# A change to a kernel

A Trainium2 kernel in raw Bass. Each change is traced through the code before it is run; then its result is given, and at the end why.

## The inputs

From the reference program:

~~~python
kernel_name = 'mk_audio_tower_d1_tok_audfeat512_r4_ba0586'
~~~

The reference program's inputs, by name, type and shape:

~~~text
x: float32 [16, 8008, 1]
L0_tok_W: float32 [128, 64]
L0_tok_pos_embed: float32 [1, 250, 128]
L0_attn_A: float32 [2, 128, 16]
L0_attn_D_skip: float32 [2, 128]
L0_attn_WB: float32 [2, 128, 16]
L0_attn_bB: float32 [2, 16]
L0_attn_WC: float32 [2, 128, 16]
L0_attn_bC: float32 [2, 16]
L0_attn_Wdt: float32 [2, 128, 128]
L0_attn_bdt: float32 [2, 128]
L0_attn_Wlin: float32 [2, 128, 128]
L0_attn_blin: float32 [2, 128]
L0_attn_Wdec: float32 [128, 128]
L0_attn_bdec: float32 [128]
L0_ffn_Wr: float32 [128, 8]
L0_ffn_br: float32 [8]
L0_ffn_W1: float32 [8, 128, 512]
L0_ffn_b1: float32 [8, 512]
L0_ffn_W2: float32 [8, 512, 128]
L0_ffn_b2: float32 [8, 128]
~~~

## The kernel

This version passes the check below. Parts that the changes do not touch are left out, as marked.

~~~python
import numpy as np
import concourse.bass as bass
from concourse import mybir
from contextlib import ExitStack
SEQS, LENGTH, CHANNELS, STATES, LAYERS = 16, 249, 128, 16, 2
PATCH, STRIDE = 64, 32
EXPERTS, HIDDEN, TOP = 8, 512, 2
PER_TILE = 2
TOK = PER_TILE * LENGTH
TILES = SEQS // PER_TILE
TOKENS = SEQS * LENGTH
SLOTS = TILES * LAYERS
GROUPS = CHANNELS // (128 // STATES)
GCH = CHANNELS // GROUPS
BANK = 512
CHUNK = 125
CHUNKS = 4
# ... lines 18 to 21 left out
BLOCKS = (TOKENS * TOP) // 128 + EXPERTS
# ... lines 23 to 29 left out
def audio_tower(nc, x_rows, w_tok, pos, a_cols, w_dt, w_b, w_c, w_lin, w_dec, vecs, w_r, b_r, w_up, w_down,
# ... lines 31 to 34 left out
    ALU, ACT, AX = mybir.AluOpType, mybir.ActivationFunctionType, mybir.AxisListType
    with ExitStack() as ctx:
        def sb(name, shape, dt=f32):
            return ctx.enter_context(nc.sbuf_tensor(name, shape, dt))
        def sem(name):
            return ctx.enter_context(nc.semaphore(name))
        rows = sb("rows", [PATCH, SEQS, LENGTH])
        wtok = sb("wtok", [PATCH, CHANNELS])
        pos2 = sb("pos2", [128, PER_TILE, LENGTH])
        acol = sb("acol", [128, LAYERS, GROUPS])
        wdt = sb("wdt", [128, LAYERS, 128])
        wb16 = sb("wb16", [128, LAYERS, STATES])
        wc16 = sb("wc16", [128, LAYERS, STATES])
        wb = sb("wb", [128, LAYERS, STATES, GCH])
        wc = sb("wc", [128, LAYERS, STATES, GCH])
        wlin = sb("wlin", [128, LAYERS, 128])
        wdec = sb("wdec", [128, 128])
        NV = 14
        vec = sb("vec", [128, NV])
        bdt, bbr, bcr, dsk, bln = (lambda l, k=k: vec[:, 2 * k + l:2 * k + l + 1] for k in range(5))
        bdec, epsc, zero, one = (vec[:, 10 + k:11 + k] for k in range(4))
        spread_in = sb("spread_in", [128, 8, 128])
        spreadr = sb("spreadr", [128, 8, 128], f32r)
        gath = sb("gath", [128, 4, 32])
        mean_w = sb("mean_w", [128, 128])
        ident = sb("ident", [128, 128])
        wr = sb("wr", [128, EXPERTS])
# ... lines 62 to 65 left out
        before_in = sb("before_in", [CHUNK, CHUNK])
        beforeb = sb("beforeb", [CHUNK, CHUNK], bf16)
# ... lines 68 to 76 left out
        hT = sb("hT", [128, TILES * TOK])
        Y = [sb(f"Y{l}", [128, TOK]) for l in range(LAYERS)]
# ... lines 79 to 86 left out
        cen_w = sb("cen_w", [128, 128])
        dskip = sb("dskip", [128, LAYERS, 128])
        act_y = sb("act_y", [128, TOK])
        lin1 = sb("lin1", [128, TOK])
# ... lines 91 to 93 left out
        dx = sb("dx", [128, TOK])
        dt_hi, dt_lo, dx_hi, dx_lo = (sb(n, [128, TOK], f32r) for n in ("dt_hi", "dt_lo", "dx_hi", "dx_lo"))
        cen = sb("cen", [128, TOK])
        sq = sb("sq", [128, TOK])
        rstd = sb("rstd", [128, TOK])
        h_s = sb("h_s", [128, CHUNKS * CHUNK])
        rcen = sb("rcen", [128, TOK])
        rsq = sb("rsq", [128, TOK])
        rrstd = sb("rrstd", [128, TOK])
        xn = sb("xn", [128, CHUNKS * CHUNK])
# ... lines 104 to 111 left out
        taken = sb("taken", E3, bf16)
        fill = sb("fill", [128, EXPERTS])
# ... lines 114 to 119 left out
        htok = sb("htok", [CHUNK, TILES, CHUNKS * CHANNELS])
# ... lines 121 to 124 left out
        tab = sb("tab", [128, 3])
        table = sb("table", [1, 2, BLOCKS], i32)
# ... lines 127 to 130 left out
        def lay(store, at, n, parts=128):
# ... lines 132 to 138 left out
        psum = ctx.enter_context(nc.psum_tensor("psum", [128, 8 * BANK], f32))
        def bank(k, n=TOK, p=128):
            return psum[0:p, k * BANK:k * BANK + n]
        def up_out(b, f):
            at = (2 * b + f // 2) * BANK + 128 * (f % 2)
# ... lines 144 to 149 stand in the diff
        hc_done, nsum_done = sem("hc_done"), sem("nsum_done")
        diag_done, abs_done, zexp_done, zlog_done = (sem(n) for n in ("diag_done", "abs_done", "zexp_done", "zlog_done"))
        relu_done, lin_done, linb_done = sem("relu_done"), sem("lin_done"), sem("linb_done")
        dec_done, resid_done = sem("dec_done"), sem("resid_done")
        tok_done, h_done, cenm_done, cen_done = sem("tok_done"), sem("h_done"), sem("cenm_done"), sem("cen_done")
        sq_done, var_done, ln_done, rstd_done, y0_done = (sem(n) for n in ("sq_done", "var_done", "ln_done", "rstd_done", "y0_done"))
        wdt_done, z_done, dt_done, dx_done = (sem(n) for n in ("wdt_done", "z_done", "dt_done", "dx_done"))
        hi_done, dtlo_done, dxlo_done, s_in = sem("hi_done"), sem("dtlo_done"), sem("dxlo_done"), sem("s_in")
        wb_done, b_ready, wc_done, c_ready = (sem(n) for n in ("wb_done", "b_ready", "wc_done", "c_ready"))
# ... lines 159 to 162 left out
        r_filled = sem("r_filled")
        r_pick, r_sum, r_moved = (sem("r_" + n) for n in ("pick", "sum", "moved"))
        scattered, spare_in, pad_set, padded = (sem(n) for n in ("scattered", "spare_in", "pad_set", "padded"))
        t_step, t_cols, t_rows, t_ready = (sem(n) for n in ("t_step", "t_cols", "t_rows", "t_ready"))
# ... lines 167 to 171 left out
        yb_in = [sem(f"yb_in{b}") for b in range(4)]
        half_sum, summed = sem("half_sum"), sem("summed")
        out_done = sem("out_done")
# ... lines 175 to 197 stand in the diff
            return (i % 4) * 4 + i // 4
        def scatter_half(h, layer):
            return 1 - parity_of(h, layer)
        def tile_of(tensor, t):
# ... lines 202 to 229 stand in the diff
            sp.dma_start(down_all[:], w_down).then_inc(moe_in, 16)
            sp.wait_ge(pad_set, 2)
            for k in range(BLOCKS - FEWEST):
# ... lines 233 to 236 left out
            def place_split(x, par):
                first_hi, second_hi, lo_x = ((2 * x + 1, 2 * x + 2, x + 1) if isinstance(x, int) else
                                             (sp.snap(2 * x + 1), sp.snap(2 * x + 2), sp.snap(x + 1)))
                for n, (S, hi, lo, lo_done) in enumerate(((S_dt, dt_hi, dt_lo, dtlo_done), (S_dx, dx_hi, dx_lo, dxlo_done))):
                    sp.wait_ge(hi_done, (first_hi, second_hi)[n])
                    sp.dma_start(S[par][0:64, 0, :].bitcast(f32), hi[0:64, :].bitcast(f32)).then_inc(s_in, 16)
                    sp.dma_start(S[par][64:128, 1, :].bitcast(f32), hi[64:128, :].bitcast(f32)).then_inc(s_in, 16)
                    sp.wait_ge(lo_done, lo_x)
# ... lines 245 to 251 stand in the diff
            sp.wait_ge(pad_set, 3)
            for e in range(EXPERTS):
                end = sp.value_load(ends[0:1, e:e + 1], min_val=0, max_val=SPARE - 128)
# ... lines 255 to 286 left out
        def _(pool):
# ... lines 288 to 295 left out
            def scatter(t, j, k):
                if j == 0 and k == 0:
# ... lines 298 to 300 left out
                    if not isinstance(t, int):
                        nc.gpsimd.tensor_tensor(held[:], ident[0:1, 0:1], ident[0:1, 0:1], ALU.mult)
# ... lines 303 to 310 stand in the diff
                    pool.wait_ge(scan_done, 16 * h + i + 1)
                    if not (early(h, 1) and i < 8):
                        pool.wait_ge(nsum_done, 4 * h + i // 4 - 1)
                    nc.gpsimd.tensor_tensor(hc[i % 8][:], state[i % 4][:], C[par][:], ALU.mult).then_inc(hc_done, 1)
                    if project and i == at["dt_lo"]:
                        low_dt(project[0])
                    if route[2] is not None and i in at["scatters"]:
                        scatter(route[2], scatter_half(h, layer), at["scatters"].index(i))
# ... lines 319 to 341 left out
                for b in range(2):
                    store_rows(b, turns[b], turns[b + 1], nth)
# ... lines 344 to 350 stand in the diff
                    act.wait_ge(dt_done, x)
                nc.scalar.activation(zpre[:], bank(PRE), ACT.Identity, bias=bdt(layer)).then_inc(z_done, 1)
            def z_abs(x):
                act.wait_ge(z_done, x + 1)
                nc.scalar.activation(zexp[:], zpre[:], ACT.Abs).then_inc(abs_done, 1)
            def z_exp(x):
                act.wait_ge(abs_done, x + 1)
                nc.scalar.activation(zexp[:], zexp[:], ACT.Exp, scale=-1.0).then_inc(zexp_done, 1)
            def z_log(x):
                act.wait_ge(zexp_done, x + 1)
                nc.scalar.activation(zexp[:], zexp[:], ACT.Ln, bias=one).then_inc(zlog_done, 1)
            def b_rows(x, par, layer):
                act.wait_ge(wb_done, x + 1)
                if not early(x, 2):
                    act.wait_ge(b_done, 16 * (x - 1))
                nc.scalar.activation(B[par][:], bank(PRE), ACT.Identity, bias=bbr(layer)).then_inc(b_ready, 1)
            def c_rows(x, par, layer):
                act.wait_ge(wc_done, x + 1)
                if not early(x, 2):
                    act.wait_ge(hc_done, 16 * (x - 1))
                nc.scalar.activation(C[par][:], bank(PRE), ACT.Identity, bias=bcr(layer)).then_inc(c_ready, 1)
            def high_dt(x):
                act.wait_ge(dt_done, x + 1)
                if not early(x, 1):
                    act.wait_ge(s_in, 128 * x)
                if not early(x, 2):
                    act.wait_ge(exp_done, 16 * (x - 1))
                    act.wait_ge(b_done, 16 * (x - 1))
                nc.scalar.copy(dt_hi[:], dt[:]).then_inc(hi_done, 1)
# ... lines 380 to 413 stand in the diff
                    act.wait_ge(r_xn, t)
                nc.scalar.copy(rcen[:], bank(k)).then_inc(r_cen, 1)
# ... lines 416 to 418 left out
            def route_log(t, k=POST):
                act.wait_ge(r_var, t + 1)
                nc.scalar.activation(rrstd[:], bank(k), ACT.Ln, bias=epsc).then_inc(r_ln, 1)
            def route_rstd(t):
                act.wait_ge(r_ln, t + 1)
                nc.scalar.activation(rrstd[:], rrstd[:], ACT.Exp, scale=-0.5).then_inc(r_rstd, 1)
# ... lines 425 to 457 stand in the diff
                    if not (early(h, 1) and i < 4):
                        act.wait_ge(scan_done, 16 * h + i - 3)
# ... lines 460 to 497 left out
                    if project:
# ... lines 499 to 511 left out
                        if i == at["dt_hi"]:
                            high_dt(x)
# ... lines 514 to 534 stand in the diff
            def relus(b, n):
                act.wait_ge(up_done, n)
                for f in (0, 1):
                    ins = nc.scalar.activation(hid[b][:, f, :], up_out(b, f), ACT.Relu,
                                               bias=up_w[b][:, HIDDEN + f:HIDDEN + f + 1])
# ... lines 540 to 564 left out
            with act.Fori(0, TILES) as t:
# ... lines 566 to 570 left out
                act.dma_start(tile[:, 3 * CHUNK:TOK, :].rearrange("a p d -> p (a d)"),
                              yb[0:CHUNK_TOK[3], bass.ds(t, 1), 0, 3, :].rearrange("p t d -> p (t d)")).then_inc(out_done, 16)
# ... lines 573 to 579 stand in the diff
            nc.vector.memset(padding[:, CHANNELS:ROW].bitcast(i32), NOWHERE).then_inc(pad_set, 1)
# ... lines 581 to 590 stand in the diff
                for wide, narrow in ((wb, wb16), (wc, wc16)):
                    nc.vector.tensor_copy(wide[:, l, :, :],
                                          narrow[:, l, :].unsqueeze(2).to_broadcast([128, STATES, GCH])).then_inc(consts, 1)
            def normal(t, h):
# ... lines 595 to 616 left out
            def route_norm(t):
                dve.wait_ge(r_rstd, t + 1)
# ... lines 619 to 632 stand in the diff
                elif n == 2:
                    nv.tensor_tensor(prob[:], prob[:], over_experts(small_k[:]), ALU.subtract).then_inc(r_shift, 1)
# ... lines 635 to 658 left out
                elif n == 18:
                    if not early(t, 1):
                        dve.wait_ge(r_prefix, t)
# ... lines 662 to 671 stand in the diff
                elif n == 21:
                    dve.wait_ge(r_pick, t + 1)
                    for choice in range(TOP):
                        ins = nv.tensor_reduce(seat_f[:, choice, :], (pick, same)[choice][:], AX.X, ALU.add)
# ... lines 676 to 689 left out
            STEPS = 18
            normal(0, None)
# ... lines 692 to 699 stand in the diff
                    nc.vector.tensor_tensor(bank(DX + i % 3), bank(DX + i % 3), B[par][:], ALU.mult).then_inc(b_done, 1)
                def chain(ops, t, i, half):
                    for n, where in ops.items():
                        if where == i + half / 2:
                            route_op(t, n)
                dve.wait_ge(b_ready, h + 1)
                drive(0)
                for i in range(GROUPS):
                    if i + 1 < GROUPS:
                        drive(i + 1)
                    if route[1] is not None:
                        chain(at["r_chain"], route[1], i, 0)
                    if route[3] is not None:
                        chain(at["r_seat_chain"], route[3], i, 0)
                    dve.wait_ge(exp_done, 16 * h + i + 1)
                    dve.wait_ge(b_done, 16 * h + i + 1)
                    if not (early(h, 1) and i < 4):
                        dve.wait_ge(hc_done, 16 * h + i - 3)
                    nc.vector.tensor_tensor_scan(state[i % 4][:], decay[i % 4][:].rearrange("p b t -> p (b t)"),
                                                 bank(DX + i % 3), 0.0, ALU.mult, ALU.add).then_inc(scan_done, 1)
                    if embed is not None and i == at["normal"]:
                        normal(embed, h)
                    if project:
                        x, l, _ = project
                        if i == at["dt"]:
                            step(x)
                        if i == at["dx"]:
                            step_times_y(x, l)
                        if i == at["dx_lo"]:
                            low_dx(x)
                    if route[1] is not None:
                        if i == at["r_xn"]:
                            route_norm(route[1])
                        chain(at["r_chain"], route[1], i, 1)
                    if route[3] is not None:
# ... lines 735 to 748 stand in the diff
                ins.then_inc(t_step, 1)
# ... lines 750 to 767 left out
            link(nc.vector.tensor_tensor(tab[:, 2:3], tab[:, 2:3], spare, ALU.mult))
            link(nc.vector.tensor_tensor(tab[:, 0:1], tab[:, 0:1], tab[:, 2:3], ALU.add))
# ... lines 770 to 776 stand in the diff
                nc.vector.tensor_copy(down_w[b][:], down_all[:, bass.ds(e, 1), :].rearrange("p e n -> p (e n)")).then_inc(down_copied, 1)
# ... lines 778 to 780 left out
            def relus(b, n):
                dve.wait_ge(up_done, n)
                for f in (2, 3):
                    ins = nc.vector.tensor_scalar(hid[b][:, f, :], up_out(b, f),
# ... lines 785 to 817 left out
            def combine(t, fetched, q):
                dve.wait_ge(yb_in[q], fetched)
                for choice in range(TOP):
                    if choice:
                        dve.wait_ge(half_sum, t + 1)
                    for k in range(CHUNKS):
# ... lines 824 to 826 left out
                        ins = nc.vector.scalar_tensor_tensor(
# ... lines 828 to 831 left out
            with dve.Fori(0, TILES // 4) as j:
                for q in range(4):
# ... lines 834 to 855 stand in the diff
                if layer == 0:
                    pe.wait_ge(y0_done, ready)
                else:
                    pe.wait_ge(linb_done, ready)
                if not early(x, 1):
                    pe.wait_ge(c_ready, x)
                if embed is not None:
                    pe.wait_ge(ln_done, embed + 1)
                nc.tensor.matmul(bank(PRE), wdt[:, layer, :], Y[layer][:], start=True, stop=True).then_inc(wdt_done, 1)
# ... lines 865 to 868 left out
            def project_c(x, layer):
# ... lines 870 to 886 stand in the diff
                for quad in range(4):
                    ins = nc.tensor.matmul(psum[32 * quad:32 * quad + 32, NSUM * BANK:NSUM * BANK + TOK],
                                           dskip[:, layer, 32 * quad:32 * quad + 32], Y[layer][:], start=True, stop=False)
                ins.then_inc(diag_done, 1)
            def sum_states(h, k):
                pe.wait_ge(hc_done, 16 * h + 4 * k + 4)
                for i in range(4 * k, 4 * k + 4):
                    quad = group(i) // 4
# ... lines 895 to 946 stand in the diff
                    g = group(i)
                    if not (early(h, 1) and i < 2):
# ... lines 949 to 957 left out
                    if i == at["diag"]:
                        skip_term(h, layer)
# ... lines 960 to 966 stand in the diff
                        sum_states(h, i // 4 - 1)
# ... lines 968 to 985 stand in the diff
                            variance(embed)
# ... lines 987 to 1018 stand in the diff
                pe.wait_ge(xg_in[q], 16 * nth)
                nc.tensor.transpose(bank(6 + q % 2, 128), xg[q][:, 0:CHANNELS], ident[:]).then_inc(turned, 1)
            def up(b, m):
                pe.wait_ge(xT_ready, m + 1)
                pe.wait_ge(up_copied, m + 1)
                for f in range(FCH):
                    ins = nc.tensor.matmul(up_out(b, f),
# ... lines 1026 to 1057 left out
    at = lambda n: g["L0_attn_" + n]
# ... lines 1059 to 1063 left out
    spread = np.zeros((128, 8, 128), np.float32)
    gather = np.zeros((128, 4, 32), np.float32)
# ... lines 1066 to 1069 left out
    before = np.triu(np.ones((CHUNK, CHUNK), np.float32), 1)
# ... lines 1071 to 1100 left out
~~~

## The check

Each version is built for the chip and then run in the instruction-level simulator with its race detector on. The run must end, and the outputs must be finite and agree with the reference within bounds. A version can fail by a data race, a semaphore race, a deadlock, NaN or inf, wrong values, a read of memory that it has not written, or a refusal by the build. The simulator fills memory that was never written with NaN and refuses most reads of bytes that still belong to an earlier tile.

## Change 1, to the kernel above

~~~diff
--- before.py
+++ after.py
@@ -144,6 +144,7 @@
             return psum[:, at:at + 128]
         DT, DX, NSUM, POST, PRE = 0, 2, 5, 6, 7
         param_in, tok_in, moe_in = sem("param_in"), sem("tok_in"), sem("moe_in")
+        embed_in, centre_set = sem("embed_in"), sem("centre_set")
         consts = sem("consts")
         rep_dt, rep_dx = sem("rep_dt"), sem("rep_dx")
         exp_done, b_done, scan_done = sem("exp_done"), sem("b_done"), sem("scan_done")
@@ -175,23 +176,23 @@
         block = ctx.enter_context(nc.Block())
         def run_slots(engine, slot):
             def pair(t, a, b, c):
-                slot(2 * t - 1, layer=0, after=(t - 2, 1), project=(2 * t, 1, 2 * t - 2), late=False, embed=t + 1 if a else None,
+                slot(2 * t - 1, layer=0, after=(t - 2, 1), project=(2 * t, 1, 2 * t - 2), embed=t + 1 if a else None,
                      route=(t - 2, None, t - 3 if b else None, t - 3 if b else None))
                 if c:
-                    slot(2 * t, layer=1, after=(t, 0), project=(2 * t + 1, 0, t + 2), late=False, embed=None,
+                    slot(2 * t, layer=1, after=(t, 0), project=(2 * t + 1, 0, t + 2), embed=None,
                          route=(None, t - 2, t - 3 if b else None, None))
-            slot(0, layer=0, after=None, project=(1, 0, 2), late=True, embed=1)
-            slot(1, layer=0, after=(0, 0), project=(2, 1, 1), late=True, embed=2)
-            slot(2, layer=1, after=(1, 0), project=(3, 0, 3), late=False, embed=None)
+            slot(0, layer=0, after=None, project=(1, 0, 2), embed=1)
+            slot(1, layer=0, after=(0, 0), project=(2, 1, 1), embed=2)
+            slot(2, layer=1, after=(1, 0), project=(3, 0, 3), embed=None)
             pair(2, True, False, True)
             with engine.Fori(3, TILES - 1) as t:
                 pair(t, True, True, True)
             pair(TILES - 1, False, True, False)
             h = 2 * TILES - 2
-            slot(h, layer=1, after=(TILES - 1, 0), project=(h + 1, 1, h), late=True, embed=None,
+            slot(h, layer=1, after=(TILES - 1, 0), project=(h + 1, 1, h), embed=None,
                  route=(None, TILES - 3, TILES - 4, None))
-            slot(h + 1, layer=1, after=(TILES - 2, 1), project=None, late=False, embed=None,
-                 route=(TILES - 2, None, TILES - 3, TILES - 3))
+            slot(h + 1, layer=1, after=(TILES - 2, 1), project=None, embed=None,
+                 route=(TILES - 2, TILES - 2, TILES - 3, TILES - 3))
         def parity_of(h, layer):
             return h % 2 if isinstance(h, int) else 1 - layer
         def group(i):
@@ -202,28 +203,42 @@
             return tensor[:, bass.ds(t * TOK, TOK)]
         def early(x, n):
             return isinstance(x, int) and x < n
-        def place(late, seating):
-            at = dict(wdt=0, z=1, abs=2, wb=3, exp=3, b=4, ln=4, dt=5, wc=5, c=6, dt_hi=6, dx=6, dt_lo=7, dx_hi=8, dx_lo=9,
-                      sum3=2, relu=4, diag=6, lin=8, lin_b=9, dec=10, resid=12,
-                      tok=9, h=10, cenm=12, cen=13, sq=13, var=14, lnv=14, rstd=15, normal=15)
-            at.update(r_cenm=13, r_cen=14, r_sq=15,
-                      r_var=1, r_ln=2, r_rstd=3, r_xn=4, r_logit=5, r_pexp=7, r_trh=9, r_htok=10, r_trx=10, r_staged=12,
-                      r_prefix=0,
-                      r_chain={**{n: 5.5 + n / 2 for n in range(3)}, **{n: 7.5 + (n - 3) / 2 for n in range(3, 19)}},
+        def place(h, layer):
+            h = h if isinstance(h, int) else None
+            first, second, before_last, last = (h == k for k in (0, 1, SLOTS - 2, SLOTS - 1))
+            def project(o):
+                return dict(wdt=o, z=o + 1, abs=o + 2, wb=o + 3, exp=o + 3, b=o + 4, ln=o + 4, dt=o + 5, wc=o + 6, c=o + 7,
+                            dx=o + 6, dt_hi=o + 7, dt_lo=o + 8, dx_hi=o + 9, dx_lo=o + 10)
+            at = dict(sum3=3, relu=4, diag=7, lin=8, lin_b=9, dec=11, resid=12,
+                      tok=9, h=10, cenm=12, cen=13, sq=13, var=15, lnv=15, rstd=15, normal=15,
+                      r_cenm=14, r_cen=14, r_sq=15, r_var=1, r_ln=2, r_rstd=3, r_xn=3, r_logit=6, r_pexp=9, r_trh=10, r_htok=11,
+                      r_trx=13, r_staged=14, r_prefix=0,
+                      r_chain={**{n: 5.5 + n / 2 for n in range(3)}, **{n: 8 + (n - 3) / 2 for n in range(3, 19)}},
                       r_seat_chain={n: 1.5 + (n - 19) / 2 for n in range(19, 24)},
-                      scatters=(6, 8, 10, 12) if seating else (0, 3, 6, 9))
-            if late:
-                at.update(wdt=10, z=11, wb=11, abs=12, b=12, wc=12, exp=13, ln=14, c=14, dt=15, dx=15, dt_hi=15, dt_lo=15,
-                          dx_hi=15, dx_lo=15, r_trh=3, r_htok=4, r_trx=5, r_staged=9, scatters=(0, 2, 4, 6),
-                          tok=0, h=1, cenm=2, cen=3, sq=4, var=5, lnv=6, rstd=7, normal=8)
+                      scatters=(5, 7, 9, 11) if layer == 0 else (0, 2, 4, 6), **project(layer))
+            if first:
+                at.update(diag=0, tok=None, h=None, cenm=None, cen=None, sq=None, var=None, lnv=None, rstd=None, normal=0,
+                          **project(3))
+            if second or before_last:
+                at.update(sum3=2, relu=3, diag=5, lin=5, lin_b=6, wdt=7, z=8, abs=9, wb=9, exp=10, b=11, ln=11, dt=10, wc=12,
+                          c=13, dx=11, dt_hi=13, dx_hi=14, dt_lo=12, dx_lo=13,
+                          tok=0, h=1, cenm=3, cen=4, sq=4, var=6, lnv=6, rstd=7, normal=6,
+                          r_trh=0, r_htok=1, r_trx=14, r_staged=15, r_logit=8, r_pexp=11,
+                          r_chain={**{n: 7 + n / 2 for n in range(3)}, **{n: 10 + (n - 3) // 3 * 0.5 * 2 for n in range(3, 19)}})
+            if last:
+                at.update(sum3=2, relu=3, diag=5, lin=5, lin_b=6, dec=7, resid=8, r_cenm=9, r_cen=10, r_sq=11, r_var=12, r_ln=13,
+                          r_rstd=14, r_xn=14, r_trh=11, r_htok=12, r_logit=None, r_pexp=None, r_trx=None, r_staged=None,
+                          r_chain={}, scatters=(5, 7, 9, 11))
             return at
-        PARAM_DMAS = 19
-        CONSTS = 2 + 4 + 1 + 2 * LAYERS + LAYERS + 5
+        PARAM_DMAS = 15
+        CONSTS = 4 + 3 + 3 + LAYERS * 3
         @block.sync
         def _(sp):
-            for dst, src in ((wtok[:], w_tok), (wdt[:], w_dt), (wb16[:], w_b), (wc16[:], w_c), (vec[:], vecs),
-                             (acol[:], a_cols), (pos2[:, 0, :], pos), (pos2[:, 1, :], pos), (spread_in[:], spread),
-                             (gath[:], gather), (wlin[:], w_lin), (wdec[:], w_dec), (ident[:], eye), (before_in[:], before),
+            for dst, src in ((wtok[:], w_tok), (ident[:], eye), (pos2[:, 0, :], pos), (pos2[:, 1, :], pos)):
+                sp.dma_start(dst, src).then_inc(embed_in, 16)
+            for dst, src in ((wdt[:], w_dt), (vec[:], vecs), (wb16[:], w_b), (wc16[:], w_c),
+                             (acol[:], a_cols), (spread_in[:], spread),
+                             (gath[:], gather), (wlin[:], w_lin), (wdec[:], w_dec), (before_in[:], before),
                              (wr[:], w_r), (brr[:], b_r), (sml[:], small), (plc[:, 0, :], places[:, 0, :]), (plc[:, 1, :], places[:, 1, :])):
                 sp.dma_start(dst, src).then_inc(param_in, 16)
             sp.dma_start(up_all[:], w_up).then_inc(moe_in, 16)
@@ -245,7 +260,7 @@
                     sp.dma_start(S[par][64:128, 0, :].bitcast(f32), lo[0:64, :].bitcast(f32)).then_inc(s_in, 16)
                     sp.dma_start(S[par][0:64, 1, :].bitcast(f32), lo[64:128, :].bitcast(f32)).then_inc(s_in, 16)
             place_split(0, 0)
-            def slot(h, layer, after, project, late, embed, route=(None,) * 4):
+            def slot(h, layer, after, project, embed, route=(None,) * 4):
                 if project:
                     place_split(project[0], 1 - parity_of(h, layer))
             run_slots(sp, slot)
@@ -303,8 +318,8 @@
                 n = CHUNK_TOK[k]
                 nc.gpsimd.indirect_dma_start(out=queue, out_offset=bass.IndirectOffsetOnAxis(ap=seats[0:n, j, k:k + 1], axis=0),
                                              in_=staged[0:n, j, k, :], in_offset=None).then_inc(scattered, 16)
-            def slot(h, layer, after, project, late, embed, route=(None,) * 4):
-                at = place(late, route[3] is not None)
+            def slot(h, layer, after, project, embed, route=(None,) * 4):
+                at = place(h, layer)
                 par = parity_of(h, layer)
                 pool.wait_ge(c_ready, h + 1)
                 for i in range(GROUPS):
@@ -344,7 +359,6 @@
         @block.scalar
         def _(act):
             nc.scalar.preload_act_table_set("natural_log_exp_and_others")
-            act.wait_ge(param_in, 16 * PARAM_DMAS)
             def z_rows(x, layer):
                 act.wait_ge(wdt_done, x + 1)
                 if not early(x, 1):
@@ -380,34 +394,34 @@
             def high_dx(x):
                 act.wait_ge(dx_done, x + 1)
                 nc.scalar.copy(dx_hi[:], dx[:]).then_inc(hi_done, 1)
-            def h_rows(t):
+            def h_rows(t, k=PRE):
                 act.wait_ge(tok_done, t + 1)
-                nc.scalar.copy(tile_of(hT, t), bank(PRE)).then_inc(h_done, 1)
-            def centred(t):
+                nc.scalar.copy(tile_of(hT, t), bank(k)).then_inc(h_done, 1)
+            def centred(t, k=PRE):
                 act.wait_ge(cenm_done, t + 1)
                 if not early(t, 1):
                     act.wait_ge(y0_done, t)
-                nc.scalar.copy(cen[:], bank(PRE)).then_inc(cen_done, 1)
+                nc.scalar.copy(cen[:], bank(k)).then_inc(cen_done, 1)
             def squared(t):
                 act.wait_ge(cen_done, t + 1)
                 nc.scalar.activation(sq[:], cen[:], ACT.Square).then_inc(sq_done, 1)
-            def log_variance(t):
+            def log_variance(t, k=PRE):
                 act.wait_ge(var_done, t + 1)
-                nc.scalar.activation(rstd[:], bank(PRE), ACT.Ln, bias=epsc).then_inc(ln_done, 1)
+                nc.scalar.activation(rstd[:], bank(k), ACT.Ln, bias=epsc).then_inc(ln_done, 1)
             def inverse_std(t):
                 act.wait_ge(ln_done, t + 1)
                 nc.scalar.activation(rstd[:], rstd[:], ACT.Exp, scale=-0.5).then_inc(rstd_done, 1)
             def relu(h):
                 act.wait_ge(nsum_done, 4 * h + 4)
                 nc.scalar.activation(act_y[:], bank(NSUM), ACT.Relu).then_inc(relu_done, 1)
-            def lin_bias(h, layer):
+            def lin_bias(h, layer, k=POST):
                 act.wait_ge(lin_done, h + 1)
-                nc.scalar.activation((Y[1], lin1)[layer][:], bank(POST), ACT.Identity, bias=bln(layer)).then_inc(linb_done, 1)
-            def residual(t):
+                nc.scalar.activation((Y[1], lin1)[layer][:], bank(k), ACT.Identity, bias=bln(layer)).then_inc(linb_done, 1)
+            def residual(t, k=POST):
                 act.wait_ge(dec_done, t + 1)
                 if not early(t, 1):
                     act.wait_ge(r_trh, t)
-                nc.scalar.activation(h_s[:, 0:TOK], bank(POST), ACT.Identity, bias=bdec).then_inc(resid_done, 1)
+                nc.scalar.activation(h_s[:, 0:TOK], bank(k), ACT.Identity, bias=bdec).then_inc(resid_done, 1)
             def route_centred(t, k=POST):
                 act.wait_ge(r_cenm, t + 1)
                 if not early(t, 1):
@@ -425,33 +439,37 @@
             def route_exp(t):
                 act.wait_ge(r_shift, t + 1)
                 nc.scalar.activation(prob[:], prob[:], ACT.Exp).then_inc(r_pexp, 1)
-            def route_htok(t):
+            def route_htok(t, k=PRE):
                 act.wait_ge(r_trh, t + 1)
-                nc.scalar.copy(htok[:, bass.ds(t, 1), :].rearrange("p t n -> p (t n)"), bank(PRE, 512, CHUNK)).then_inc(r_htok, 1)
-            def route_staged(t):
+                nc.scalar.copy(htok[:, bass.ds(t, 1), :].rearrange("p t n -> p (t n)"), bank(k, 512, CHUNK)).then_inc(r_htok, 1)
+            def route_staged(t, at=PRE):
                 act.wait_ge(r_trx, t + 1)
                 if not early(t, 1):
                     act.wait_ge(scattered, 128 * t)
                 for j in range(TOP):
                     nc.scalar.copy(staged[:, j, :, 0:CHANNELS],
-                                   bank(PRE, 512, CHUNK).rearrange("p (k d) -> p k d", k=CHUNKS)).then_inc(r_staged, 1)
-            def prepare(x, par, layer):
-                z_rows(x, layer)
-                b_rows(x, par, layer)
-                z_abs(x)
-                c_rows(x, par, layer)
-                z_exp(x)
-                z_log(x)
-                high_dt(x)
-                high_dx(x)
+                                   bank(at, 512, CHUNK).rearrange("p (k d) -> p k d", k=CHUNKS)).then_inc(r_staged, 1)
             h_rows(0)
+            h_rows(1, POST)
             centred(0)
             squared(0)
+            act.wait_ge(param_in, 16 * PARAM_DMAS)
             log_variance(0)
             inverse_std(0)
-            prepare(0, 0, 0)
-            def slot(h, layer, after, project, late, embed, route=(None,) * 4):
-                at = place(late, route[3] is not None)
+            z_rows(0, 0)
+            centred(1, POST)
+            squared(1)
+            b_rows(0, 0, 0)
+            z_abs(0)
+            z_exp(0)
+            z_log(0)
+            c_rows(0, 0, 0)
+            high_dt(0)
+            high_dx(0)
+            log_variance(1, POST)
+            inverse_std(1)
+            def slot(h, layer, after, project, embed, route=(None,) * 4):
+                at = place(h, layer)
                 par = parity_of(h, layer)
                 for i in range(GROUPS):
                     act.wait_ge(rep_dt, 16 * h + i + 1)
@@ -514,21 +532,18 @@
                         if i == at["dx_hi"]:
                             high_dx(x)
             run_slots(act, slot)
-            route_log(TILES - 2)
-            route_rstd(TILES - 2)
             relu(SLOTS - 1)
             route_exp(TILES - 2)
-            route_htok(TILES - 2)
+            lin_bias(SLOTS - 1, 1, k=0)
             route_staged(TILES - 2)
-            lin_bias(SLOTS - 1, 1)
-            residual(TILES - 1)
-            route_centred(TILES - 1)
+            residual(TILES - 1, k=1)
+            route_centred(TILES - 1, k=0)
             route_squared(TILES - 1)
-            route_log(TILES - 1)
+            route_log(TILES - 1, k=1)
             route_rstd(TILES - 1)
+            route_htok(TILES - 1, k=3)
             route_exp(TILES - 1)
-            route_htok(TILES - 1)
-            route_staged(TILES - 1)
+            route_staged(TILES - 1, at=4)
             def copy_x(b, n, first=False):
                 act.wait_ge(turned, n)
                 nc.scalar.copy(xT[b][:], bank(6 + b, 128)).then_inc(xT_ready, 1)
@@ -573,7 +588,7 @@
             act.wait_ge(out_done, 16 * 2 * TILES)
         @block.vector
         def _(dve):
-            nc.vector.memset(mean_w[:], 1.0 / CHANNELS).then_inc(consts, 1)
+            nc.vector.memset(mean_w[:], 1.0 / CHANNELS).then_inc(centre_set, 1)
             for k in range(4):
                 nc.vector.memset(decay[k][:, :, 0:1], 0.0).then_inc(consts, 1)
             nc.vector.memset(padding[:, 0:CHANNELS], 0.0).then_inc(pad_set, 1)
@@ -581,10 +596,11 @@
             nc.vector.memset(h_s[:, TOK:CHUNKS * CHUNK], 0.0).then_inc(consts, 1)
             nc.vector.memset(xn[:, TOK:CHUNKS * CHUNK], 0.0).then_inc(consts, 1)
             nc.vector.memset(onesb[:], 1.0).then_inc(consts, 1)
+            dve.wait_ge(embed_in, 16 * 4)
+            nc.vector.tensor_scalar(cen_w[:], ident[:], 1.0 / CHANNELS, None, ALU.subtract).then_inc(centre_set, 1)
             dve.wait_ge(param_in, 16 * PARAM_DMAS)
             nc.vector.tensor_copy(beforeb[:], before_in[:]).then_inc(consts, 1)
             nc.vector.tensor_copy(fill[:], region).then_inc(consts, 1)
-            nc.vector.tensor_scalar(cen_w[:], ident[:], 1.0 / CHANNELS, None, ALU.subtract).then_inc(consts, 1)
             nc.vector.tensor_copy(spreadr[:], spread_in[:]).then_inc(consts, 1)
             for l in range(LAYERS):
                 nc.vector.tensor_scalar(dskip[:, l, :], ident[:], dsk(l), None, ALU.mult).then_inc(consts, 1)
@@ -619,14 +635,14 @@
                 if not early(t, 1):
                     dve.wait_ge(r_trx, t)
                 nc.vector.tensor_tensor(xn[:, 0:TOK], rcen[:], rrstd[:], ALU.mult).then_inc(r_xn, 1)
-            def route_op(t, n):
+            def route_op(t, n, logits_in=POST, counts_in=POST):
                 if n in LINKED:
                     dve.wait_ge(r_step, t * STEPS + LINKED[n])
                 nv, fo = nc.vector, over_chunks(first_of[0:CHUNK, :])
                 j, of = (0, prob) if n < 11 else (1, left)
                 if n == 0:
                     dve.wait_ge(r_logit, t + 1)
-                    lg = bank(POST, CHUNKS * EXPERTS, CHUNK).rearrange("p (k e) -> p k e", k=CHUNKS)
+                    lg = bank(logits_in, CHUNKS * EXPERTS, CHUNK).rearrange("p (k e) -> p k e", k=CHUNKS)
                     nv.tensor_tensor(prob[:], lg, over_chunks(brr[0:CHUNK, :]), ALU.add).then_inc(r_step, 1)
                 elif n == 1:
                     nv.tensor_reduce(small_k[:], prob[:], AX.X, ALU.max).then_inc(r_step, 1)
@@ -662,10 +678,10 @@
                     nv.tensor_tensor(taken[:], same[:], over_experts(valid), ALU.mult).then_inc(r_mask, 1)
                 elif n == 19:
                     dve.wait_ge(r_prefix, t + 1)
-                    rank = bank(POST, CHUNKS * EXPERTS, CHUNK).rearrange("p (k e) -> p k e", k=CHUNKS)
+                    rank = bank(counts_in, CHUNKS * EXPERTS, CHUNK).rearrange("p (k e) -> p k e", k=CHUNKS)
                     nv.tensor_tensor(seat[:], rank, over_chunks(fill[0:CHUNK, :]), ALU.add).then_inc(r_step, 1)
                 elif n == 20:
-                    nv.tensor_tensor(fill[:], fill[:], psum[:, POST * BANK + 64:POST * BANK + 64 + EXPERTS], ALU.add).then_inc(r_filled, 1)
+                    nv.tensor_tensor(fill[:], fill[:], bank(counts_in, 64 + EXPERTS)[:, 64:], ALU.add).then_inc(r_filled, 1)
                     for choice in range(TOP):
                         ins = nv.tensor_tensor((pick, same)[choice][:], hot[choice][:], seat[:], ALU.mult)
                     ins.then_inc(r_pick, 1)
@@ -692,8 +708,8 @@
             step(0)
             step_times_y(0, 0)
             low_dx(0)
-            def slot(h, layer, after, project, late, embed, route=(None,) * 4):
-                at = place(late, route[3] is not None)
+            def slot(h, layer, after, project, embed, route=(None,) * 4):
+                at = place(h, layer)
                 par = parity_of(h, layer)
                 def drive(i):
                     dve.wait_ge(rep_dx, 16 * h + i + 1)
@@ -735,14 +751,12 @@
                         chain(at["r_seat_chain"], route[3], i, 1)
             run_slots(dve, slot)
             for n in range(19):
-                if n == 0:
-                    route_norm(TILES - 2)
                 route_op(TILES - 2, n)
+            route_norm(TILES - 1)
             for n in range(19, OPS):
                 route_op(TILES - 2, n)
-            route_norm(TILES - 1)
             for n in range(OPS):
-                route_op(TILES - 1, n)
+                route_op(TILES - 1, n, logits_in=2, counts_in=0)
             count = [0]
             def link(ins):
                 count[0] += 1
@@ -770,7 +784,7 @@
             link(nc.vector.tensor_tensor(tmp, here, expert, ALU.mult))
             nc.vector.tensor_reduce(tab[:, 1:2], tmp, AX.X, ALU.add).then_inc(t_cols, 1)
             dve.wait_ge(t_rows, 1)
-            nc.vector.tensor_copy(table[:].rearrange("a c m -> a (c m)"), bank(4, 2 * BLOCKS, 1)).then_inc(t_ready, 1)
+            nc.vector.tensor_copy(table[:].rearrange("a c m -> a (c m)"), bank(NSUM, 2 * BLOCKS, 1)).then_inc(t_ready, 1)
             dve.wait_ge(moe_in, 32)
             dve.wait_ge(t_ready, 1)
             def copy_down(e, b):
@@ -834,22 +848,22 @@
                     combine(4 * j + q, 32 * j + 32, q)
         @block.tensor
         def _(pe):
-            pe.wait_ge(param_in, 16 * PARAM_DMAS)
-            pe.wait_ge(consts, CONSTS)
+            pe.wait_ge(embed_in, 16 * 4)
             pe.wait_ge(tok_in, 32)
-            def tokens(t, prepared):
+            pe.wait_ge(centre_set, 2)
+            def tokens(t, prepared, k=PRE):
                 if prepared is not None:
                     pe.wait_ge(c_ready, prepared)
-                nc.tensor.matmul(bank(PRE), wtok[:], rows[:].rearrange("p b t -> p (b t)")[:, bass.ds(t * TOK, TOK)],
+                nc.tensor.matmul(bank(k), wtok[:], rows[:].rearrange("p b t -> p (b t)")[:, bass.ds(t * TOK, TOK)],
                                  start=True, stop=False)
-                nc.tensor.matmul(bank(PRE), ident[:], pos2[:].rearrange("p b t -> p (b t)"), start=False,
+                nc.tensor.matmul(bank(k), ident[:], pos2[:].rearrange("p b t -> p (b t)"), start=False,
                                  stop=True).then_inc(tok_done, 1)
-            def centre(t):
+            def centre(t, k=PRE):
                 pe.wait_ge(h_done, t + 1)
-                nc.tensor.matmul(bank(PRE), cen_w[:], tile_of(hT, t), start=True, stop=True).then_inc(cenm_done, 1)
-            def variance(t):
+                nc.tensor.matmul(bank(k), cen_w[:], tile_of(hT, t), start=True, stop=True).then_inc(cenm_done, 1)
+            def variance(t, k=PRE):
                 pe.wait_ge(sq_done, t + 1)
-                nc.tensor.matmul(bank(PRE), mean_w[:], sq[:], start=True, stop=True).then_inc(var_done, 1)
+                nc.tensor.matmul(bank(k), mean_w[:], sq[:], start=True, stop=True).then_inc(var_done, 1)
             def project_dt(x, layer, ready, embed=None, staged_tiles=None):
                 if staged_tiles is not None and not early(staged_tiles, 1):
                     pe.wait_ge(r_staged, 2 * staged_tiles)
@@ -870,17 +884,17 @@
                 pe.wait_ge(b_ready, x + 1)
                 nc.tensor.matmul(bank(PRE), wc[:, layer, :, :].rearrange("p n j -> p (n j)"), Y[layer][:],
                                  start=True, stop=True).then_inc(wc_done, 1)
-            def linear(h, layer, route=(None, None)):
+            def linear(h, layer, logits_of=None, counts_of=None, k=POST):
                 pe.wait_ge(relu_done, h + 1)
-                if route[1] is not None:
-                    pe.wait_ge(r_shift, route[1] + 1)
-                if route[0] is not None and not early(route[0], 1):
-                    pe.wait_ge(r_seats, route[0])
-                nc.tensor.matmul(bank(POST), wlin[:, layer, :], act_y[:], start=True, stop=True).then_inc(lin_done, 1)
-            def decode(h, t):
+                if logits_of is not None:
+                    pe.wait_ge(r_shift, logits_of + 1)
+                if counts_of is not None:
+                    pe.wait_ge(r_filled, counts_of + 1)
+                nc.tensor.matmul(bank(k), wlin[:, layer, :], act_y[:], start=True, stop=True).then_inc(lin_done, 1)
+            def decode(h, t, k=POST):
                 pe.wait_ge(linb_done, h + 1)
-                nc.tensor.matmul(bank(POST), wdec[:], lin1[:], start=True, stop=False)
-                nc.tensor.matmul(bank(POST), ident[:], tile_of(hT, t), start=False, stop=True).then_inc(dec_done, 1)
+                nc.tensor.matmul(bank(k), wdec[:], lin1[:], start=True, stop=False)
+                nc.tensor.matmul(bank(k), ident[:], tile_of(hT, t), start=False, stop=True).then_inc(dec_done, 1)
             def skip_term(h, layer):
                 if not early(h, 1):
                     pe.wait_ge(relu_done, h)
@@ -895,52 +909,60 @@
                     ins = nc.tensor.matmul(psum[32 * quad:32 * quad + 32, NSUM * BANK:NSUM * BANK + TOK],
                                            gath[:, group(i) % 4, :], hc[i % 8][:], start=False, stop=(k == 3))
                 ins.then_inc(nsum_done, 1)
-            def route_centre(t):
+            def route_centre(t, k=POST):
                 pe.wait_ge(resid_done, t + 1)
-                nc.tensor.matmul(bank(POST), cen_w[:], h_s[:, 0:TOK], start=True, stop=True).then_inc(r_cenm, 1)
-            def route_variance(t):
+                nc.tensor.matmul(bank(k), cen_w[:], h_s[:, 0:TOK], start=True, stop=True).then_inc(r_cenm, 1)
+            def route_variance(t, k=POST):
                 pe.wait_ge(r_sq, t + 1)
-                nc.tensor.matmul(bank(POST), mean_w[:], rsq[:], start=True, stop=True).then_inc(r_var, 1)
-            def route_logits(t):
+                nc.tensor.matmul(bank(k), mean_w[:], rsq[:], start=True, stop=True).then_inc(r_var, 1)
+            def route_logits(t, k=POST, free=None):
                 pe.wait_ge(r_xn, t + 1)
-                for k in range(CHUNKS):
-                    ins = nc.tensor.matmul(psum[0:CHUNK, POST * BANK + EXPERTS * k:POST * BANK + EXPERTS * (k + 1)],
-                                           xn[:, CHUNK * k:CHUNK * (k + 1)], wr[:], start=True, stop=True)
+                if free is not None:
+                    pe.wait_ge(linb_done, free)
+                for c in range(CHUNKS):
+                    ins = nc.tensor.matmul(psum[0:CHUNK, k * BANK + EXPERTS * c:k * BANK + EXPERTS * (c + 1)],
+                                           xn[:, CHUNK * c:CHUNK * (c + 1)], wr[:], start=True, stop=True)
                 ins.then_inc(r_logit, 1)
-            def route_turn_h(t, prepared=None):
+            def turn_chunks(of, k):
+                for c in range(CHUNKS):
+                    ins = nc.tensor.transpose(psum[0:CHUNK, k * BANK + 128 * c:k * BANK + 128 * (c + 1)],
+                                              of[:, CHUNK * c:CHUNK * (c + 1)], ident[:])
+                return ins
+            def route_turn_h(t, prepared=None, k=PRE):
                 if prepared is not None:
                     pe.wait_ge(c_ready, prepared)
-                for k in range(CHUNKS):
-                    ins = nc.tensor.transpose(psum[0:CHUNK, PRE * BANK + 128 * k:PRE * BANK + 128 * (k + 1)],
-                                              h_s[:, CHUNK * k:CHUNK * (k + 1)], ident[:])
-                ins.then_inc(r_trh, 1)
-            def route_turn_x(t):
+                turn_chunks(h_s, k).then_inc(r_trh, 1)
+            def route_turn_x(t, prepared=None, k=PRE):
                 pe.wait_ge(r_xn, t + 1)
                 pe.wait_ge(r_htok, t + 1)
-                for k in range(CHUNKS):
-                    ins = nc.tensor.transpose(psum[0:CHUNK, PRE * BANK + 128 * k:PRE * BANK + 128 * (k + 1)],
-                                              xn[:, CHUNK * k:CHUNK * (k + 1)], ident[:])
-                ins.then_inc(r_trx, 1)
-            def route_prefix(t):
+                if prepared is not None:
+                    pe.wait_ge(c_ready, prepared)
+                turn_chunks(xn, k).then_inc(r_trx, 1)
+            def route_prefix(t, k=POST):
                 pe.wait_ge(r_mask, t + 1)
-                at0 = POST * BANK
-                for k in range(CHUNKS):
-                    dst = psum[0:CHUNK, at0 + EXPERTS * k:at0 + EXPERTS * (k + 1)]
-                    for q in range(k):
+                at0 = k * BANK
+                for c in range(CHUNKS):
+                    dst = psum[0:CHUNK, at0 + EXPERTS * c:at0 + EXPERTS * (c + 1)]
+                    for q in range(c):
                         nc.tensor.matmul(dst, onesb[:, 0:CHUNK], taken[:, q, :], start=(q == 0), stop=False)
-                    nc.tensor.matmul(dst, beforeb[:], taken[:, k, :], start=(k == 0), stop=True)
+                    nc.tensor.matmul(dst, beforeb[:], taken[:, c, :], start=(c == 0), stop=True)
                 for q in range(CHUNKS):
                     ins = nc.tensor.matmul(psum[:, at0 + 64:at0 + 64 + EXPERTS], onesb[:], taken[:, q, :], start=(q == 0),
                                            stop=(q == CHUNKS - 1))
                 ins.then_inc(r_prefix, 1)
             tokens(0, None)
+            tokens(1, None, POST)
             centre(0)
+            centre(1, POST)
             variance(0)
+            pe.wait_ge(param_in, 16 * PARAM_DMAS)
+            pe.wait_ge(consts, CONSTS)
             project_dt(0, 0, 1)
             project_b(0, 0)
+            variance(1, POST)
             project_c(0, 0)
-            def slot(h, layer, after, project, late, embed, route=(None,) * 4):
-                at = place(late, route[3] is not None)
+            def slot(h, layer, after, project, embed, route=(None,) * 4):
+                at = place(h, layer)
                 par = parity_of(h, layer)
                 pe.wait_ge(s_in, 128 * (h + 1))
                 for i in range(GROUPS):
@@ -960,7 +982,7 @@
                     if after:
                         t, l = after
                         if i == at["lin"]:
-                            linear(h - 1, l, route)
+                            linear(h - 1, l, route[1] if (at["r_logit"] or GROUPS) < i else None, route[3])
                         if i == at["dec"] and l == 1:
                             decode(h - 1, t)
                     if i in (7, 11, 15):
@@ -968,18 +990,20 @@
                     if route[0] is not None and i == at["r_cenm"]:
                         route_centre(route[0])
                     if route[1] is not None:
-                        for name, job in (("r_var", route_variance), ("r_logit", route_logits), ("r_trh", route_turn_h),
-                                          ("r_trx", route_turn_x)):
-                            if i == at[name]:
-                                if job is route_turn_h:
-                                    job(route[1], h + 1 if late else h + 2)
-                                else:
-                                    job(route[1])
+                        t = route[1]
+                        if i == at["r_var"]:
+                            route_variance(t)
+                        if i == at["r_logit"]:
+                            route_logits(t, free=h if isinstance(h, int) and h == SLOTS - 2 else None)
+                        if i == at["r_trh"]:
+                            route_turn_h(t, (h + 1 if i < at["wdt"] else h + 2) if project else None)
+                        if i == at["r_trx"]:
+                            route_turn_x(t, h + 2)
                     if route[3] is not None and i == at["r_prefix"]:
                         route_prefix(route[3])
                     if embed is not None:
                         if i == at["tok"]:
-                            tokens(embed, (h + 1 if late else h + 2))
+                            tokens(embed, (h + 1 if at["tok"] < at["wdt"] else h + 2))
                         if i == at["cenm"]:
                             centre(embed)
                         if i == at["var"]:
@@ -987,32 +1011,30 @@
                     if project:
                         x, l, ready = project
                         if i == at["wdt"]:
-                            project_dt(x, l, ready, embed if late else None,
-                                       route[1] + 1 if late and route[1] is not None else route[0])
+                            if route[1] is not None and at["r_htok"] < i:
+                                pe.wait_ge(r_htok, route[1] + 1)
+                            project_dt(x, l, ready, embed if embed is not None and at["lnv"] is not None and at["lnv"] < i else None,
+                                       route[0])
                         if i == at["wb"]:
                             project_b(x, l)
                         if i == at["wc"]:
                             project_c(x, l)
             run_slots(pe, slot)
-            route_variance(TILES - 2)
+            route_logits(TILES - 2)
+            route_turn_x(TILES - 2)
             sum_states(SLOTS - 1, 3)
-            route_logits(TILES - 2)
-            route_turn_h(TILES - 2)
-            route_turn_x(TILES - 2)
+            linear(SLOTS - 1, 1, k=0)
+            decode(SLOTS - 1, TILES - 1, k=1)
+            route_centre(TILES - 1, k=0)
             route_prefix(TILES - 2)
-            pe.wait_ge(r_seats, TILES - 1)
-            linear(SLOTS - 1, 1)
-            decode(SLOTS - 1, TILES - 1)
-            route_centre(TILES - 1)
-            route_variance(TILES - 1)
-            route_logits(TILES - 1)
-            pe.wait_ge(r_staged, 2 * TILES - 2)
-            route_turn_h(TILES - 1)
-            route_turn_x(TILES - 1)
-            route_prefix(TILES - 1)
+            route_variance(TILES - 1, k=1)
+            route_logits(TILES - 1, k=2)
+            route_turn_h(TILES - 1, k=3)
+            route_turn_x(TILES - 1, k=4)
+            route_prefix(TILES - 1, k=0)
             pe.wait_ge(t_cols, 1)
             for c in range(2):
-                ins = nc.tensor.matmul(psum[0:1, 4 * BANK + c * BLOCKS:4 * BANK + (c + 1) * BLOCKS], tab[0:BLOCKS, c:c + 1],
+                ins = nc.tensor.matmul(psum[0:1, NSUM * BANK + c * BLOCKS:NSUM * BANK + (c + 1) * BLOCKS], tab[0:BLOCKS, c:c + 1],
                                        ident[0:BLOCKS, 0:BLOCKS], start=True, stop=True)
             ins.then_inc(t_rows, 1)
             def turn_x(q, nth, m):
~~~

### Trace

1. The hunks in order.
 - New semaphores `embed_in`, `centre_set`.
 - `run_slots` drops `late`; the last slot's route becomes `(6, 6, 5, 5)`.
 - `place(h, layer)` has new timetables, `PARAM_DMAS = 15`, a new `CONSTS`, and split SP loads.
 - ACT loses its first `param_in` wait and gains bank arguments and a new prologue and tail.
 - DVE signals `mean_w` and `cen_w` on `centre_set`, and its tail reads banks 2, 0 and 5.
 - PE embeds tile 1 in POST early, waits `r_filled` instead of `r_seats`, and spreads its tail over banks 0 to 4.

2. Counts. The param list holds wdt, vec, wb16, wc16, acol, spread_in, gath, wlin, wdec, before_in, wr, brr, sml and two plc, which is 15. Four more go to `embed_in`, waited at 64. Old CONSTS was 2+4+1+4+2+5 = 18; two increments moved, and 4+3+3+6 = 16. Every wait on either DMA semaphore is for the full total.

3. Does ACT read a parameter too early? Before `act.wait_ge(param_in, 16 * PARAM_DMAS)` it runs `h_rows(0)`, `h_rows(1, POST)`, `centred(0)` and `squared(0)`, which name no vec column. `epsc` is first used after the wait. PE reads ident, pos2 and wtok after `embed_in`, rows after `tok_in`, and cen_w and mean_w after `centre_set` 2. Closed.

4. Prologue with two tiles. `centre(1, POST)` waits h_done 2, so POST has been read. `centred(1, POST)` waits y0_done 1, after DVE used cen and rstd for tile 0. `squared(1)` overwrites sq after ACT saw var_done 1. `variance(1, POST)` waits sq_done 2. Is there a cycle? PE `project_dt(0,0,1)` needs y0_done 1 (ACT `inverse_std(0)`), ACT `z_rows` needs wdt_done, and `variance(1)` needs the `squared(1)` that stands before `b_rows`. No edge points back.

5. Slot 0. tok through rstd are None, so nothing is embedded twice; `normal(1, 0)` runs at DVE i=0 and diag at PE i=0. The body of `normal` is left out, so its wait on diag cannot be read; diag now stands at or before normal in every slot. `project_dt(1,0,2)` at i=3 waits y0_done 2, which DVE i=0 supplies. The `lnv is not None` test avoids comparing None.

6. Slot 1, PRE. tok=0 waits c_ready 2, given by c=10 of slot 0. Then h=1, cenm=3, cen=4, var=6, lnv=6. wdt=7 passes embed since 6<7, so PE waits ln_done 3. DVE's normal at 6 wants rstd from ACT i=7: does that stall for ever? ACT's exp 7 wants scan_done 16+4, and DVE has issued scan 6. PE's i=7 wants linb_done 1 from ACT i=6. It moves.
 The same question arises for dt=10 against ln=11, dt_lo=12 against dt_hi=13, and dx_lo=13 against dx_hi=14. ACT leads DVE by one trip; its guard is `16 * h + i - 3`, four deep. All proceed.

7. Middle slots, PRE. Layer 0 with o=0: wdt 0, z 1, wb 3, b 4, wc 6, c 7, then tok 9 with c_ready h+2. Layer 1 with o=1: c 8, trh 10, htok 11, trx 13, staged 14. The next slot 2t-1 waits `r_staged` 2(t-2), covering tile t-3 staged in slot 2t-2. After layer 0's lnv 15, slot 2t's project waits y0_done t+2, which follows ln.

8. Middle slots, POST. Prefix at 0 and seat ops at 1.5 to 3.5; lin at 8 now waits `r_filled`. Op 19 reads rank before op 20 adds the counts and increments, on one DVE queue, so both reads precede lin. In layer 1 logits stand at 6 and lin at 8 waits r_shift, since 6<8. DVE op 3 at 8.0 needs r_pexp from ACT i=9: exp 9 needs six scans and eight are done; PE i=9 needs scan 6. No cycle.

9. Slot 14. lin=5 has no r_shift wait because r_logit=8. Does it overwrite the variance that ACT reads at i=2? lin waits relu_done 14, and relu is issued at ACT i=3 after that Ln; the Trainium skill on PSUM calls the ScalarE queue strict FIFO. Logits at 8 wait linb_done 14, the fourteenth lin_bias. Y[1] is rewritten at lin_b=6 only after diag, which precedes lin on PE. PRE: trh 0 waits c_ready 15, wdt 7 waits r_htok 6 since 1<7, and trx 14 waits c_ready 16. Ops 3 to 18 fall at 10 through 15; op 3 needs ACT i=11, whose guard is eight scans with ten done.

10. Slot 15. `route_turn_h` at 11 gets prepared None, while ACT read PRE for `route_staged(5)` at slot 14, i=15. PE's lin at 5 waits relu_done 15, which ACT issues later than that read. `residual(6)` waits r_trh 6. The chain dec 7, resid 8, cenm 9, cen 10, sq 11, var 12, ln 13, rstd 14, xn 14 runs forward. Lin waits r_filled 6.

11. Tail. `linear(k=0)` and `decode(k=1)` take the DT banks after relu_done 16, which follows every exp. `route_centre(k=0)` comes after linb, and `route_variance(k=1)` after resid. Banks 2, 3 and 4 were last read by scans; PE uses them after r_xn 8, issued by DVE after every scan. `route_prefix(7, k=0)` follows rcen's read. DVE `route_norm(7)` waits r_rstd 8, needing PE past `route_prefix(6)`, which needs r_mask from op 18, issued before the norm. ACT `route_staged(6)` needs 768 of `scattered`, tiles 0 to 5 only. The Pool tail that issues the last of these is left out and unchanged.

12. Readers of moved banks match: logits 2/2, prefix 0/0, h 3/3, x 4/4, table NSUM/NSUM. `bank(counts_in, 64 + EXPERTS)[:, 64:]` gives the same eight columns at POST. Each op is on VectorE or ScalarE with one PSUM operand, which is legal. NSUM's last earlier reader is relu(15), long before t_cols.

13. Weighing. No count is off and no wait cycle was found. The riskiest new access is trh writing PRE in slot 15 without a wait of its own; `pe.wait_ge(relu_done, h + 1)` in `linear` closes it through ACT order. What remains open is the unseen body of `normal` and the unseen guards of the low halves. The forecast is a pass.

Verdict before the run: it passes the check (chance of passing: 77 in 100).

### Result

The version passed the check.

## Why change 1 passed

A near version failed with a data race:

~~~text
PsumBankConflict: PSUM bank conflict (core 0): PE WRITE(psum) and the earlier Activation READ(psum) both use PSUM bank 4, partitions 0-31, and nothing orders them: the earlier instruction is Activation instruction #528 and engine PE is only synchronized with Activation instructions through #526.
Prior Instruction I-2390 : ACT TensorCopy out=[dt.float32@staged_set+516:[[1032, 125], [129, 4], [1, 128]]] in=[dt.float32@psum_set+2048:[[4096, 125], [1, 512]]]  update:S[r_staged]++1
[cut]
~~~

From that version to this one:

~~~diff
--- before.py
+++ after.py
@@ -785,5 +785,5 @@
             nc.vector.tensor_reduce(tab[:, 1:2], tmp, AX.X, ALU.add).then_inc(t_cols, 1)
             dve.wait_ge(t_rows, 1)
-            nc.vector.tensor_copy(table[:].rearrange("a c m -> a (c m)"), bank(4, 2 * BLOCKS, 1)).then_inc(t_ready, 1)
+            nc.vector.tensor_copy(table[:].rearrange("a c m -> a (c m)"), bank(NSUM, 2 * BLOCKS, 1)).then_inc(t_ready, 1)
             dve.wait_ge(moe_in, 32)
             dve.wait_ge(t_ready, 1)
@@ -1035,5 +1035,5 @@
             pe.wait_ge(t_cols, 1)
             for c in range(2):
-                ins = nc.tensor.matmul(psum[0:1, 4 * BANK + c * BLOCKS:4 * BANK + (c + 1) * BLOCKS], tab[0:BLOCKS, c:c + 1],
+                ins = nc.tensor.matmul(psum[0:1, NSUM * BANK + c * BLOCKS:NSUM * BANK + (c + 1) * BLOCKS], tab[0:BLOCKS, c:c + 1],
                                        ident[0:BLOCKS, 0:BLOCKS], start=True, stop=True)
             ins.then_inc(t_rows, 1)
~~~

The easiest place to break was the small table matmul at the end of PE's tail. The tail now puts `route_turn_x(TILES - 1, k=4)` in bank 4, and ACT reads that bank in `route_staged(TILES - 1, at=4)`, two copies that each increment `r_staged`.

After it PE waits only on DVE signals before writing the table: `pe.wait_ge(r_mask, t + 1)` in `route_prefix(TILES - 1, k=0)`, then `pe.wait_ge(t_cols, 1)`. The DVE tail printed here shows no wait on those ACT copies.

The near version wrote the table to `4 * BANK`. Its message names the pair: a PE write to bank 4 and an Activation read, `in=[dt.float32@psum_set+2048...` with `update:S[r_staged]++1`, unordered. The write is therefore the table matmul.

In this version the matmul writes `NSUM * BANK`, bank 5, and DVE copies from `bank(NSUM, 2 * BLOCKS, 1)`. Bank 5's last ACT reader is `relu(SLOTS - 1)`, and `linear(SLOTS - 1, 1, k=0)` makes PE wait `relu_done`. Before the change the turned rows lay in PRE, bank 7, so a table in bank 4 met no ACT reader of them.

The rule is the message's, and the PSUM page agrees: TensorE writing and ScalarE reading one bank and quadrant together collide.

On a chip. No chip run of this version is shown, and a pass in the simulator leaves that open.

The trace in hindsight. Step 12 decided it: "NSUM's last earlier reader is relu(15), long before t_cols" is the closing fact, though it does not quote the `relu_done` wait that makes the order firm. Step 13 ranked another access, `route_turn_h` in slot 15, as riskiest; the near version's fault lay at the table's bank instead.

Step 8's "DVE op 3 at 8.0 needs r_pexp from ACT i=9" is not shown to be false, but it is not fully checked. `r_pexp=9` and the turn 8 + 0/2 = 8.0 hold; the lines that place ACT's call and op 3's wait are left out, so the need is an inference.

Steps 5 and 11 rest on left-out lines for `normal` and Pool's tail. The pass settles the doubts about `normal` and the low halves for the simulator only.

To carry over. When a tail is spread over more PSUM banks, check each later write to a reused bank against that bank's last reader on another engine, and find the wait that orders the two.
